# A change to a kernel

A Trainium2 kernel in raw Bass. Each change is traced through the code before it is run; then its result is given, and at the end why.

## The inputs

From the reference program:

~~~python
kernel_name = 'mk_adj_preln_d4_adj_r2_2b8be6'
~~~

The reference program's inputs, by name, type and shape:

~~~text
x: float32 [4096, 128]
adj: float32 [4096, 4096]
L0_gnn_gat_W: float32 [3, 128, 128]
L0_gnn_gat_a: float32 [3, 256, 1]
L0_gnn_edge_Wih: float32 [384, 128]
L0_gnn_edge_Whh: float32 [384, 128]
L0_gnn_edge_bih: float32 [384]
L0_gnn_edge_bhh: float32 [384]
L0_gnn_node_Wih: float32 [384, 128]
L0_gnn_node_Whh: float32 [384, 128]
L0_gnn_node_bih: float32 [384]
L0_gnn_node_bhh: float32 [384]
L1_gnn_weight: float32 [128, 128]
L1_gnn_bias: float32 [128]
L2_gnn_W: float32 [128, 128]
L2_gnn_attn_src: float32 [1, 128]
L2_gnn_attn_dst: float32 [1, 128]
L3_gnn_evals: float32 [4096]
L3_gnn_t: float32 [1]
~~~

## The kernel

This version passes the check below. Parts that the changes do not touch are left out, as marked.

~~~python
from contextlib import ExitStack, nullcontext
import concourse.bass as bass
from concourse import mybir
F32 = mybir.dt.float32
BF16 = mybir.dt.bfloat16
I32 = mybir.dt.int32
ALU = mybir.AluOpType
ACT = mybir.ActivationFunctionType
AX = mybir.AxisListType
P = 128
N = 4096
C = 128
T = N // P
CH = 512
Q = N // CH
B = CH // P
G = T // B
SLOT = B * CH
HALF = N // 2
HEADS = 3
N_LOADS = 18
STEPS = 2 * T
HRING = 5
FAR = 3e38
BIG = 1e30
FAR_UNIT = 2.0 ** 64
STEEP = 2.0 ** 126
# ... lines 28 to 35 left out
class Chain:
    def __init__(self, engine, sem):
        self.engine, self.sem, self.at, self.n = engine, sem, 0, 0
# ... lines 39 to 45 left out
    def enter(self, i, per):
        self.kept, self.per = self.at + self.n, per
        self.at, self.n = i * per + self.kept, 0
    def leave(self, times):
        assert self.n == self.per, (self.n, self.per)
        self.at, self.n = self.kept + times * self.per, 0
class Count:
    def __init__(self):
        self.at, self.n = 0, 0
# ... lines 55 to 57 left out
    def enter(self, i, per):
        self.kept, self.per = self.at + self.n, per
        self.at, self.n = i * per + self.kept, 0
    def leave(self, times):
        assert self.n == self.per, (self.n, self.per)
        self.at, self.n = self.kept + times * self.per, 0
def s_flat(s, i):
    return s[:, 3 * i:3 * i + 3, :].rearrange("p a t -> p (a t)")
def build(nc, x, adj, adjT, diag, gatW, gatWT, gata, wih, whh, bih, bhh, w1, bias1, w2, att_s, att_d,
          evals, t_in, ident_in, notI_in, sel_in, out):
    PASS_EDGES, PASS_MAX, PASS_HYP, PASS_GATMAX, PASS_SPEC, PASS_BACK = range(6)
    used = [8 * p + 8 * (p > PASS_MAX) for p in range(6)]
    ctx = ExitStack()
    with ctx:
# ... lines 72 to 76 left out
        arena = sb("arena", [P, 189 * 256])
        def at(kb, *dims, dt=F32):
            n = 1
            for d in dims:
                n *= d
            words = n if dt == F32 else n // 2
            start = int(kb * 256)
            v = arena[:, start:start + words]
            if dt != F32:
                v = v.bitcast(dt)
            if len(dims) == 1:
                return v
            names = "abcd"[:len(dims)]
            return v.rearrange(f"p ({' '.join(names)}) -> p {' '.join(names)}", **dict(zip(names, dims)))
        ring = [at(8 * s, SLOT) for s in range(G)]
        ring_all = at(0, G * SLOT)
        groups = [r.rearrange("p (b i) -> p b i", b=B) for r in ring]
        X = at(64, T, C)
        R = 80
# ... lines 96 to 104 left out
        V, VR = at(R + 90, T, 2 * HEADS), at(R + 91, T, 2 * HEADS)
# ... lines 106 to 108 left out
        sup_c = at(R + 107, CH)
        rows = at(R + 80, P)[0:HEADS * T, :]
        e_bc = at(R + 32, 2 * HEADS, HALF)
        no_edge, not_positive_edge = (at(R + 80 + 4 * i, HALF, dt=BF16) for i in range(2))
        signed_e = at(R + 88, HALF)
        logits = [at(R + 16, HALF), at(R + 24, HALF), at(R + 96, HALF)]
# ... lines 115 to 117 left out
        probs = [at(o, HALF) for o in probs_at]
        nm_at = ((R + 16, R + 24, R + 8), (40, 48, 56))
        nm_bc = [[at(o, HALF) for o in row] for row in nm_at]
        supT = at(R + 32, N)
        attT = [at(R + 8, HALF), at(R + 56, HALF)]
# ... lines 123 to 125 left out
        junk = at(R + 86, B, C)
        M1 = at(R + 32, T, C)
        TMP = at(R + 48, T, C)
        ACC = at(R + 64, T, C)
        chunk = at(R + 80, CH)
        src_bc = at(R + 16, N)
# ... lines 132 to 138 stand in the diff
        den_c = at(R + 106, CH)
        gat_p = [at(R + o, HALF) for o in (16, 24, 82, 90)]
        ident = sb("ident", [P, P])
        not_i = sb("not_i", [P, P], BF16)
        sel = sb("sel", [P, 8])
        wx = [sb(f"wih{i}", [P, 3 * C]) for i in range(2)]
# ... lines 145 to 153 left out
        dg = sb("dg", [P, T])
# ... lines 155 to 159 left out
        nmx = sb("nmx", [P, G * HEADS])
        nmf = sb("nmf", [P, 3, HEADS * T])
        s = sb("s", [P, 19, T])
        s4 = sb("s4", [P, 13, B])
        bn, mv = sb("bn", [P, B, 6]), sb("mv", [P, B, 2])
        ln = sb("ln", [P, 4, B])
        ones = sb("ones", [P, 1])
        sup_d = nc.dram_tensor("sup_d", (P, CH + N), F32, kind="Internal").ap()
# ... lines 168 to 173 stand in the diff
            squares_ready dve_chain signed_chain plain_chain edges_scaled blocks_cleared edge_cols_copied
            ln_var ln_sd h_ready tiles_turned turn_copied u_ready v_ready v_copied v19_ready masks_ready diagonal_ready
            support_copied support_stored edges_summed edges_ready edges_stored edge_cols_turned flag_ready
            e_broadcast logits_ready logits_used row_max_final den_scaled den_ready nm_turned nm_rows_ready
            nm_stored hw_ready hw_copied probs_ready probs_free heads_ready exponents_ready att_copied
# ... lines 179 to 186 stand in the diff
        loaded = [sem(f"tile_loaded{i}") for i in range(G)]
        gat_loaded = [sem(f"gat_loaded{i}") for i in range(G)]
        nm_loaded = [sem(f"nm_loaded{i}") for i in range(2)]
        heads_loaded = [sem(f"heads_loaded{i}") for i in range(HRING)]
        cells_loaded = [sem(f"cells_loaded{i}") for i in range(Q // 2)]
        x_loaded = [sem(f"x_loaded{i}") for i in range(4)]
        freed = [sem(f"tile_freed{i}") for i in range(G)]
        x_v = x.rearrange("(t p) c -> p t c", p=P)
        out_v = out.rearrange("(t p) c -> p t c", p=P)
        natural = adj.rearrange("(r p) j -> p r j", p=P)
        streams = {PASS_EDGES: adjT, PASS_HYP: adjT, PASS_SPEC: adj, PASS_BACK: adjT}
        def diagonal_blocks(slot):
            step = CH + P
            return arena[:, slot * SLOT:slot * SLOT + B * step].rearrange("p (b k) -> p b k", k=step)[:, :, 0:P]
        def settle(engine, name):
            engine.sem_inc(S[name], 1)
        block = ctx.enter_context(nc.Block())
        @block.sync
# ... lines 205 to 212 stand in the diff
                sp.dma_start(dst, src).then_inc(S["first_loaded"], 16)
            for g in range(G):
                sp.sem_inc(freed[g], 1)
            for p in range(6):
                if p == PASS_MAX:
                    v = adjT.rearrange("(t p) i -> p t i", p=P)
                    for half in range(2):
                        with sp.Fori(0, 4) as i:
                            for g in range(G):
                                n = used[p] + half * 8 + g // 4 + 1
                                for slot, dst, src in (
                                        (g % 4, ring[g % 4], natural[:, bass.ds(i * G + g, 1), half * HALF:(half + 1) * HALF]
                                         .rearrange("p r j -> p (r j)")),
                                        (4 + g % 4, groups[4 + g % 4], v[:, B * g:B * g + B, bass.ds(i * CH + half * 4 * CH, CH)])):
                                    sp.wait_ge(freed[slot], i * 2 + n)
                                    sp.dma_start(dst, src).then_inc(loaded[slot], 16)
                    for n in range(STEPS):
                        half, t, slot = n // T, n % T, n % HRING
                        if n < HRING:
                            sp.wait_ge(freed[slot], used[PASS_HYP] + 1)
                        else:
                            sp.wait_ge(S["heads_ready"], HEADS * (n - HRING + 1))
                        sp.dma_start(ring[slot], adjT[t * P:(t + 1) * P, half * HALF:(half + 1) * HALF])\
# ... lines 236 to 247 stand in the diff
                            sp.wait_ge(freed[slot], used[PASS_SPEC] + 1)
                        else:
                            sp.wait_ge(S["gat_w_ready"], n - G + 1)
                        sp.dma_start(ring[slot], adjT[t * P:(t + 1) * P, half * HALF:(half + 1) * HALF])\
                            .then_inc(gat_loaded[slot], 16)
                else:
                    v = streams[p].rearrange("(t p) i -> p t i", p=P)
                    if p == PASS_SPEC:
                        for g in range(G):
                            sp.wait_ge(S["gat_w_ready"], STEPS - G + g + 1)
                            sp.dma_start(groups[g], v[:, B * g:B * g + B, 0:CH]).then_inc(loaded[g], 16)
                    with sp.Fori(1 if p == PASS_SPEC else 0, Q) as q:
                        for g in range(G):
                            load(p, q, g, v[:, B * g:B * g + B, bass.ds(q * CH, CH)])
        @block.gpsimd
        def _(pool):
            pool.memset(ones[:], 1.0).then_inc(S["ones_ready"], 1)
            for name, n in (("logits_used", 3), ("probs_free", 4)):
                for _ in range(n):
                    pool.engine_nop().then_inc(S[name], 1)
            loads = [(sel[:], sel_in), (gw, gatW), (w1s[:], w1), (w2s[:], w2),
                     (avec[:, 0, :], bias1), (avec[:, 1, :], att_s), (avec[:, 2, :], att_d),
                     (dg[:], diag), (ev[:], evals), (tv[:], t_in)]
# ... lines 271 to 273 left out
            for dst, src in loads:
                pool.dma_start(dst, src).then_inc(S["const_loaded"], 16)
            pool.wait_ge(S["turn_copied"], G)
            pool.dma_start(hT_d, HT).then_inc(S["hT_stored"], 16)
# ... lines 278 to 283 left out
            def broadcast(first_row, half, place, signal):
                for h in range(HEADS):
                    pool.dma_start(e_bc[:, place * HEADS + h, :],
                                   e_d[first_row + h, half * HALF:(half + 1) * HALF].partition_broadcast(P))\
                        .then_inc(S[signal], 16)
            broadcast(0, 0, 0, "e_broadcast")
            with pool.If(any_negative):
                broadcast(HEADS, 0, 1, "second_broadcast")
            with pool.Else():
                broadcast(0, 1, 1, "second_broadcast")
            for half in range(2):
                if half:
                    with pool.If(any_negative):
                        pool.wait_ge(S["logits_ready"], 4 * G * HEADS)
# ... lines 298 to 309 stand in the diff
            pool.dma_start(nm_d, rows[:]).then_inc(S["nm_stored"], 16)
            pool.wait_ge(S["nm_stored"], 16)
            pool.wait_ge(S["logits_used"], 2 * T * HEADS + 3)
            nm_v = nm_d.rearrange("(h t) p -> h (t p)", h=HEADS)
            for half in range(2):
                for h in range(HEADS):
                    if half == 0 and h == HEADS - 1:
                        pool.wait_ge(S["hw_turned"], G)
                    if half == 1:
                        pool.wait_ge(freed[5 + h], used[PASS_HYP] + 1)
                    pool.dma_start(nm_bc[half][h], nm_v[h, half * HALF:(half + 1) * HALF].partition_broadcast(P))\
                        .then_inc(nm_loaded[half], 16)
            pool.wait_ge(S["probs_free"], HEADS * T + 4)
            pool.wait_ge(S["hT_stored"], 16)
# ... lines 324 to 326 left out
            pool.wait_ge(S["probs_free"], HEADS * STEPS + 4)
            pool.wait_ge(S["support_stored"], 16 * Q)
            for i in range(Q // 2):
                pool.dma_start(supT[:, pieces[i]], sup_d[:, CH + 2 * i * CH:CH + 2 * (i + 1) * CH]).then_inc(cells_loaded[i], 16)
# ... lines 331 to 337 left out
            for half, signal in enumerate(("src_broadcast", "src_second_broadcast")):
                pool.dma_start(src_bc[:, half * HALF:(half + 1) * HALF],
# ... lines 340 to 345 left out
            for piece, signal in ((slice(0, HALF), "first_dst_loaded"), (slice(HALF, N), "dst_loaded")):
                for h in range(2):
                    pool.dma_start(dst_all[h][:, piece], dst_v[h, piece].partition_broadcast(P)).then_inc(S[signal], 16)
            pool.memset(den_c, 0.0).then_inc(S["den_cleared"], 1)
            with pool.Fori(0, Q) as q:
                pool.wait_ge(S["ready_to_store"], q + 1)
                settle(pool, "pool_settled")
                pool.dma_start(out_v[:, bass.ds(q * B, B), :], X[:, bass.ds(q * B, B), :]).then_inc(S["out_stored"], 16)
            pool.wait_ge(S["out_stored"], 16 * Q)
        @block.tensor
        def _(pe):
            pe.wait_ge(S["first_loaded"], 64)
            pe.wait_ge(S["ones_ready"], 1)
            turned = [0]
            def turn(l):
                for k in range(G):
# ... lines 362 to 364 left out
                    for b in range(B):
                        last = pe.transpose(banks[turned[0] % 2][:, b * P:(b + 1) * P], H[:, B * k + b, :], ident[:])
# ... lines 367 to 378 left out
            def product(p, u, stationary, grows=None):
                def product_chunk(q, grows):
                    for g in range(G):
                        pe.wait_ge(loaded[g], q * 16 + 16 * (used[p] + 1))
                        if grows:
                            pe.wait_ge(grows[0], grows[1] + g + 1)
                        for b in range(B):
                            last = pe.matmul(banks[0][:], stationary[:, B * g + b, :], groups[g][:, b, :],
                                             start=(g == 0 and b == 0), stop=(g == G - 1 and b == B - 1))
                        last.then_inc(freed[g], 1)
# ... lines 389 to 391 left out
                with pe.Fori(1 if grows else 0, Q) as q:
# ... lines 393 to 414 left out
            with pe.Fori(0, Q) as q:
                for g in range(G):
# ... lines 417 to 423 left out
                    last.then_inc(freed[g], 1)
                pe.wait_ge(S["sums_copied"], q * 2 + 2)
            def add_parts(q, i):
                part = sums[:, bass.ds(q * CH, CH)]
                pe.matmul(banks[2 * i][0:4, :], sel[:, 0:4], part, start=True, stop=True)
                pe.matmul(banks[2 * i + 1][0:3, :], sel[:, 4:7], part, start=True, stop=True).then_inc(S["edges_summed"], 1)
# ... lines 430 to 443 left out
            pe.sem_inc(S["support_copied"], 1)
            for q in range(Q):
                pe.wait_ge(S["support_copied"], q + 1)
                for g in range(G):
                    pe.wait_ge(loaded[4 + g % 4], 16 * (used[PASS_MAX] + 2 * q + g // 4 + 1))
                    if g == q:
                        pe.wait_ge(S["diagonal_ready"], q + 1)
# ... lines 451 to 453 left out
                    last.then_inc(freed[4 + g % 4], 1)
            pe.wait_ge(S["den_ready"], 2)
            pe.transpose(banks[0][0:HEADS * T, 0:P], nmf[:, 2, :], ident[:]).then_inc(S["nm_turned"], 1)
            pe.wait_ge(S["support_copied"], Q + 1)
# ... lines 458 to 482 left out
            def gates(q, cell):
# ... lines 484 to 491 left out
                half, part = q // B, slice(q % B * CH, (q % B + 1) * CH)
# ... lines 493 to 525 left out
            def hyperbolic(q, first):
                if not first:
                    pe.wait_ge(S["chunk_evacuated"], q)
                for g in range(G):
# ... lines 530 to 535 left out
                    pe.wait_ge(loaded[g], q * 16 + 16 * (used[PASS_HYP] + 1))
# ... lines 537 to 539 left out
                    last.then_inc(freed[g], 1)
# ... lines 541 to 547 left out
            pe.transpose(banks[2][0:T, 0:P], s[:, 9, :], ident[:]).then_inc(S["gat_cols_turned"], 1)
# ... lines 549 to 561 left out
            def turn_denominators(half):
                pe.wait_ge(S["den_out"], half + 1)
                if half:
                    pe.wait_ge(S["acc_used"], half)
                for k in range(B):
                    last = pe.transpose(banks[4][:, k * P:(k + 1) * P], den_c[:, k * P:(k + 1) * P], ident[:])
                last.then_inc(S["den_turned"], 1)
            for n in range(STEPS):
# ... lines 570 to 575 left out
                pe.wait_ge(S["gat_w_ready"], n + 1)
# ... lines 577 to 582 left out
                for b in range(B):
                    last = pe.matmul(banks[den_banks[half]][32 * b:32 * b + 1, :], ones[:], buf[:, b * CH:(b + 1) * CH],
                                     start=first, stop=end)
                last.then_inc(S["gat_w_free"], 1)
# ... lines 587 to 593 left out
        def _(act):
# ... lines 595 to 601 left out
            def evacuate(q, p, u):
                act.wait_ge(freed[G - 1], q + (used[p] + 2))
# ... lines 604 to 616 left out
            with act.Fori(0, Q) as q:
                act.wait_ge(freed[G - 1], q + 2)
                act.activation(sums[0:VC, bass.ds(q * CH, CH)], banks[3][0:VC, :], ACT.Copy).then_inc(S["sums_copied"], 1)
                act.activation(sums[NEG0:NEG0 + VC, bass.ds(q * CH, CH)], banks[4][NEG0:NEG0 + VC, :], ACT.Copy)\
                    .then_inc(S["sums_copied"], 1)
            for q in range(Q):
# ... lines 623 to 625 left out
                act.activation(slope_p[q % 2][0:4, :], banks[2 * (q % 2)][0:4, :], ACT.Copy, scale=SLOPE)\
                    .then_inc(S["edges_sloped"], 1)
                act.activation(slope_m[q % 2][0:3, :], banks[2 * (q % 2) + 1][0:3, :], ACT.Copy, scale=SLOPE)\
# ... lines 629 to 640 left out
            row_tanh(s, 14, 14)
            for part in range(4):
                with act.Fori(0, 2) as i:
                    for g in range(G):
                        if g % 2 == 0:
                            slot = (g + 1) % 4
                            act.wait_ge(loaded[slot], i * 32 + 16 * (used[PASS_MAX] + 4 * part + (g + 1) // 4 + 1))
# ... lines 648 to 653 stand in the diff
                            k = HEADS * g + h
                            act.wait_ge(S["logits_ready"], i * (G * HEADS) + (2 * part * G * HEADS + k + 1))
                            col = DEN.rearrange("p a n -> p (a n)")[:, bass.ds(i * (G * HEADS) + (2 * part * G * HEADS + k), 1)]
                            act.activation(logits[k % 3], logits[k % 3], ACT.Exp, bias=nmx[:, k:k + 1], scale=-1.0,
                                           accum_out=col).then_inc(S["logits_used"], 1)
                        if g in (1, 6):
                            with act.If(i) if part == 0 else nullcontext():
                                if g == 1:
                                    act.wait_ge(freed[G - 1], i * 2 + (used[PASS_MAX] + 4 * part + 1))
                                    act.activation(sup_c, banks[2][:], ACT.Copy).then_inc(S["support_copied"], 1)
                                else:
                                    act.wait_ge(S["support_stored"], i * 16 + 2 * part * 16)
                                    settle(act, "act_settled")
            act.wait_ge(freed[G - 1], used[PASS_HYP] + 1)
            act.activation(sup_c, banks[2][:], ACT.Copy).then_inc(S["support_copied"], 1)
            act.wait_ge(S["row_max_final"], 1)
            act.activation(s_flat(s, 0), s_flat(s, 0), ACT.Exp).then_inc(S["den_scaled"], 1)
# ... lines 671 to 676 stand in the diff
                act.wait_ge(S["hw_ready"], t + 1)
                act.activation(hW[:, t, :], banks[1 + t % 2][:, 0:HEADS * C], ACT.Copy).then_inc(S["hw_copied"], 1)
            act.wait_ge(S["flag_ready"], 1)
            signed = act.value_load(flag_i[NEG0:NEG0 + 1, 0:1], min_val=0, max_val=1)
            def copy_heads(half):
                act.wait_ge(S["probs_free"], HEADS * T * (half + 1) + 4)
                for b in range(B):
                    last = act.activation(attT[half][:, b * CH:(b + 1) * CH], banks[B * half + b][:], ACT.Copy, scale=1.0 / HEADS)
                last.then_inc(S["att_copied"], 1)
            for k in range(HEADS * STEPS):
# ... lines 687 to 692 left out
                else:
# ... lines 694 to 696 left out
                    act.activation(probs[k % 4], arena[:, bass.ds(signed * (own - plain) + plain, HALF)], ACT.Relu,
                                   bias=ecol[:, t, 7:8], scale=-1.0).then_inc(S["depths_ready"], 1)
                    act.wait_ge(S["depths_ready"], k // HEADS + 1)
                    act.activation(probs[k % 4], probs[k % 4], ACT.Exp, scale=-1.0).then_inc(S["probs_ready"], 1)
# ... lines 701 to 703 left out
            def scale_chunk(q):
# ... lines 705 to 707 left out
                for b in range(B):
                    last = act.activation(x_add[:, b * C:(b + 1) * C], banks[3][:, b * C:(b + 1) * C], ACT.Copy,
                                          scale=dg[:, B * q + b:B * q + b + 1])
                last.then_inc(S["gru_scaled"], 1)
            def relu_chunk(q):
                act.wait_ge(S["ln_factors"], q + 1)
                for b in range(B):
                    t = B * q + b
                    last = act.activation(H[:, t, :], X[:, t, :], ACT.Relu, bias=ln[:, 2, b:b + 1], scale=ln[:, 1, b:b + 1])
# ... lines 717 to 727 left out
            for q in range(Q):
                for cell in range(2):
# ... lines 730 to 733 left out
                    act.activation(gr[cell], bank[0][:], ACT.Tanh, bias=bsum[:, cell, 0:1], scale=0.5).then_inc(S["gate_r"], 1)
                    act.activation(gz[cell], bank[1][:], ACT.Tanh, bias=bsum[:, cell, 1:2], scale=0.5).then_inc(S["gate_z"], 1)
# ... lines 736 to 740 left out
                    act.activation(gn[cell], gt[cell], ACT.Tanh, bias=bi[:, cell, 2:3]).then_inc(S["gate_n"], 1)
# ... lines 742 to 769 left out
            with act.Fori(0, Q) as q:
                for c, per in ((roots, 2), (tanhs, 2), (logs, 1)):
                    c.enter(q, per)
# ... lines 773 to 779 left out
                root(2, q)
                act.wait_ge(S["tiles_turned"], q + (2 * G + 1))
                act.activation(hT4, banks[5][:], ACT.Copy).then_inc(S["turn_copied"], 1)
                act.wait_ge(S["mx_done"], q + (G + 1))
                act.activation(M2[:, bass.ds(q * B, B), :].rearrange("p b c -> p (b c)"), banks[6][:], ACT.Copy)\
                    .then_inc(S["mx_copied"], 1)
            for c in (roots, tanhs, logs):
# ... lines 787 to 804 stand in the diff
            act.wait_ge(S["first_dst_loaded"], 32)
            def slopes(n):
                half, t = n // T, n % T
                if n >= 4:
                    act.wait_ge(S["gat_w_free"], n - 3)
                if n == T:
                    act.wait_ge(S["dst_loaded"], 32)
                act.activation(gat_p[n % 4], dst_all[1][:, half * HALF:(half + 1) * HALF], ACT.Identity, scale=1.0,
                               bias=s[:, 8, t:t + 1]).then_inc(S["gat_slope_ready"], 1)
            def copy_out(half):
                act.wait_ge(S["gat_w_free"], T * (half + 1))
# ... lines 816 to 820 left out
            def copy_denominators(half):
                if half:
                    act.wait_ge(S["den_turned"], half)
                else:
                    act.wait_ge(S["den_cleared"], 1)
                for b in range(B):
                    last = act.activation(den_c[32 * b:32 * b + 1, :], banks[(4, 1)[half]][32 * b:32 * b + 1, :], ACT.Copy)
                last.then_inc(S["den_out"], 1)
# ... lines 829 to 832 left out
            def store_denominators(half):
                act.wait_ge(S["den_turned"], half + 1)
# ... lines 835 to 838 left out
            for n in range(STEPS):
                if n + 2 < STEPS:
                    slopes(n + 2)
                act.wait_ge(S["gat_logit_ready"], n + 1)
                act.activation(gat_p[n % 4], gat_p[n % 4], ACT.Exp).then_inc(S["gat_exp_ready"], 1)
# ... lines 844 to 856 left out
            with act.Fori(0, Q // 2) as qq:
                for q in (qq * 2, qq * 2 + 1):
                    act.wait_ge(S["exp_in"], q + 1)
                    flat = TMP[:, bass.ds(q * B, B), :].rearrange("p b c -> p (b c)")
                    act.activation(flat, flat, ACT.Exp).then_inc(S["exp_out"], 1)
            with act.Fori(0, Q // 2) as qq:
                for q in (qq * 2, qq * 2 + 1):
                    root(3, q)
                    act.wait_ge(S["ln_factors"], q + (Q + 1))
                    for b in range(B):
                        x_row, h_row = (a[:, bass.ds(q * B + b, 1), :].rearrange("p b c -> p (b c)") for a in (X, H))
                        last = act.activation(h_row, x_row, ACT.Relu, bias=ln[:, 2, b:b + 1], scale=ln[:, 1, b:b + 1])
                    last.then_inc(S["h_ready"], 1)
                    act.wait_ge(S["h_ready"], q + (3 * G + 1))
            act.wait_ge(S["exp_in"], Q + 1)
            act.activation(s[:, 7, :], s[:, 7, :], ACT.Exp).then_inc(S["exp_out"], 1)
            act.wait_ge(S["exp_out"], Q + 1)
            with act.Fori(0, Q) as q:
                evacuate(q, PASS_SPEC, 2)
                for b in range(B):
                    last = act.activation(M1[:, bass.ds(q * B + b, 1), :].rearrange("p b c -> p (b c)"),
                                          banks[1][:, b * C:(b + 1) * C], ACT.Copy,
                                          scale=s[:, 7, :][:, bass.ds(q * B + b, 1)])
                last.then_inc(S["chunk_stored"], 1)
            with act.Fori(0, Q) as q:
                evacuate(q, PASS_BACK, 3)
                act.wait_ge(S["ready_to_store"], q + 1)
                settle(act, "act_settled")
        @block.vector
        def _(dve):
# ... lines 887 to 889 left out
            def sc(i):
                return s[:, i, :]
            def ts(o, a, s1, s2, op0, op1=ALU.bypass):
                ch(v.tensor_scalar(o, a, s1, s2, op0, op1) if s2 is not None else v.tensor_scalar(o, a, s1, None, op0))
            def tt(o, a, b_, op):
                ch(v.tensor_tensor(o, a, b_, op))
# ... lines 896 to 936 left out
            for part in range(3):
                src = V if part == 0 else VR
                dst = V19[:, :, 1 + 6 * part:7 + 6 * part]
# ... lines 940 to 942 left out
                else:
                    v.tensor_copy(dst, src).then_inc(S["v19_ready"], 1)
            dve.wait_ge(S["first_loaded"], 64)
            for q in range(Q):
                for g in range(G):
                    dve.wait_ge(loaded[g], q * 16 + 16)
                    if q == g:
                        d = diagonal_blocks(g)
                        ch(v.tensor_tensor(d, d, not_i[:].unsqueeze(1).broadcast_to([P, B, P]), ALU.mult))
                    if g >= 2:
                        dve.wait_ge(freed[g - 2], q + 2)
                    else:
                        dve.wait_ge(freed[g + 6], q + 1)
                    v.tensor_scalar(mask_pos[g % 2], groups[g], 0.0, None, ALU.is_gt).then_inc(S["masks_ready"], 1)
                    v.tensor_scalar(mask_neg[g % 2], groups[g], 0.0, None, ALU.is_lt)\
                        .then_inc(S["masks_ready"], 1)
            dve.wait_ge(S["const_loaded"], 16 * N_LOADS)
            dve.wait_ge(freed[G - 1], Q + 1)
# ... lines 961 to 982 left out
            ts(flag[at_count, :], flag[at_count, :], 1.0, None, ALU.min)
# ... lines 984 to 993 left out
            def artanh(s_, a, o):
                x_, x2, lg, se = (s_[:, i, :] for i in (9, 10, 11, 12))
                ts(x_, s_[:, a, :], CLIP, None, ALU.min)
                ts(lg, x_, -1.0, 1.0, ALU.mult, ALU.add)
# ... lines 998 to 1001 left out
                ts(se, x2, 1.0 / 17, None, ALU.mult)
# ... lines 1003 to 1005 left out
                ts(x2, x_, 0.25, None, ALU.is_lt)
                tt(se, se, x2, ALU.mult)
                ts(x2, x_, 0.25, 0.5, ALU.is_ge, ALU.mult)
# ... lines 1009 to 1015 left out
            ts(bsum[:], bsum[:], 0.5, None, ALU.mult)
# ... lines 1017 to 1019 left out
            ts(sc(13), sc(13), TINY, None, ALU.max)
            tanhed(v.tensor_copy(sc(14), sc(13)))
            ts(sc(14), sc(14), MAXNORM, None, ALU.min)
# ... lines 1023 to 1026 left out
            dve.wait_ge(S["hT_stored"], 16)
            dve.wait_ge(S["logits_used"], 3)
            def maxima_part(part, link, signed):
                half, on_diagonal = part // 2, part in (0, 3)
                if part % 2 == 0 and signed:
                    dve.wait_ge(S["e_broadcast"], 16 * HEADS * (half + 1))
                    dve.wait_ge(S["second_broadcast"], 16 * HEADS * (half + 1))
# ... lines 1034 to 1040 stand in the diff
                            dve.wait_ge(loaded[k % 4], i * 32 + 16 * (used[PASS_MAX] + 4 * part + k // 4 + 1))
                            if on_diagonal:
                                settle(dve, "dve_settled")
                                d = ring_all[:, bass.ds(i * (G * P) + (k % 4 * SLOT + k * P), P)]
                                v.tensor_tensor(d, d, not_i[:], ALU.mult).then_inc(S["blocks_cleared"], 1)
                        if on_diagonal:
                            dve.wait_ge(S["blocks_cleared"], i * G + (2 * G * half + g + 1))
                        if g % 2:
# ... lines 1049 to 1055 stand in the diff
                            if signed:
                                if h:
                                    dve.wait_ge(S["logits_ready"], i * (G * HEADS) + (2 * part * G * HEADS + k))
                                link(v.scalar_tensor_tensor(signed_e, half_rows, 0.0, e_bc[:, HEADS + h, :],
                                                            ALU.is_lt, ALU.mult))
                                link(v.tensor_tensor(signed_e, signed_e, e_row, ALU.add))
                                e_row = signed_e
                            dve.wait_ge(S["logits_used"], i * (G * HEADS) + (2 * part * G * HEADS + k + 1))
                            settle(dve, "dve_settled")
                            v.tensor_tensor_reduce(logits[k % 3], mask, e_row, FAR_UNIT, FAR,
                                                   ALU.add, ALU.min, nmx[:, k:k + 1]).then_inc(S["logits_ready"], 1)
                        dve.wait_ge(S["logits_ready"], i * (G * HEADS) + (2 * part * G * HEADS + HEADS * g + HEADS))
                        v.sem_inc(freed[g % 4], 1)
                    col = NM.rearrange("p a n -> p (a n)")[:, bass.ds(i * (G * HEADS) + 2 * part * G * HEADS, G * HEADS)]
                    link(v.tensor_copy(col, nmx[:]))
                link.leave(2)
            with dve.If(any_negative):
                for part in range(4):
                    maxima_part(part, signed_chain, True)
            with dve.Else():
                for part in range(4):
                    maxima_part(part, plain_chain, False)
# ... lines 1078 to 1100 left out
            ts(ecol[:, :, 7], ecol[:, :, HEADS - 1], -1.0, None, ALU.mult)
            def begin_tile(n, link):
                half, t, tile = n // T, n % T, ring[n % HRING]
# ... lines 1104 to 1106 left out
                if t // (T // 2) == half:
                    d = tile[:, t % (T // 2) * P:(t % (T // 2) + 1) * P]
                    link(v.tensor_tensor(d, d, not_i[:], ALU.mult))
            def exponents(k, link, signed):
                n, h = k // HEADS, k % HEADS
                half, t, buf, last = n // T, n % T, probs[k % 4], h == HEADS - 1
                if h == 0:
                    begin_tile(n, link)
                if last and not signed:
                    return
                dve.wait_ge(S["probs_free"], k + 1)
                if signed:
                    link(v.tensor_scalar(buf, ring[n % HRING], 0.0, ecol[:, t, 4 + h:5 + h], ALU.is_lt, ALU.mult))
# ... lines 1120 to 1123 left out
                    link(shifted)
                v.tensor_scalar(buf, buf if signed else nm_bc[half][h], ecol[:, t, h:h + 1], 0.0, ALU.add, ALU.min)\
                    .then_inc(S["exponents_ready"], 1)
            def heads_pass(link, signed):
                if not signed:
                    v.sem_inc(S["last_exponents_ready"], STEPS)
                for k in range(2):
                    exponents(k, link, signed)
                for k in range(HEADS * STEPS):
                    dve.wait_ge(S["probs_ready"], k + 1)
                    v.tensor_tensor(probs[k % 4], probs[k % 4], ring[k // HEADS % HRING], ALU.mult)\
                        .then_inc(S["heads_ready"], 1)
                    if k + 2 < HEADS * STEPS:
                        exponents(k + 2, link, signed)
            with dve.If(any_negative):
# ... lines 1139 to 1174 left out
            for k in range(G):
                tiles = slice(B * k, B * k + B)
                dve.wait_ge(S["mx_copied"], k + 1)
                tt(TMP[:, tiles, :], M1[:, tiles, :], avec[:, 3, :].unsqueeze(1).broadcast_to([P, B, C]), ALU.mult)
# ... lines 1179 to 1182 left out
            ts(sc(4), sc(4), TINY, None, ALU.max)
            ts(sc(6), sc(6), TINY, None, ALU.max)
# ... lines 1185 to 1187 left out
            ts(sc(8), sc(8), MAXNORM, None, ALU.min)
            over(s, 7, 8, 6)
            tt(sc(9), sc(17), sc(7), ALU.mult)
            ts(sc(9), sc(9), 2.0, 1.0, ALU.mult, ALU.add)
            tt(sc(10), sc(8), sc(8), ALU.mult)
            ts(sc(11), sc(9), y2, None, ALU.add)
            tt(sc(11), sc(11), sc(7), ALU.mult)
            ts(sc(13), sc(10), y2, None, ALU.mult)
            tt(sc(13), sc(13), sc(9), ALU.add)
            ts(sc(13), sc(13), TINY, None, ALU.max)
            ts(sc(10), sc(10), -1.0, 1.0, ALU.mult, ALU.add)
# ... lines 1199 to 1208 left out
            ts(sc(4), sc(4), TINY, None, ALU.max)
            ts(sc(5), sc(4), MAXNORM, None, ALU.min)
# ... lines 1211 to 1214 left out
            for g in range(G):
                tiles = slice(B * g, B * g + B)
                def factor(i):
                    return sc(i)[:, tiles].unsqueeze(2).broadcast_to([P, B, C])
                ch.also(v.tensor_tensor(M1[:, tiles, :], M1[:, tiles, :], factor(14), ALU.mult))
                tt(TMP[:, tiles, :], avec[:, 3, :].unsqueeze(1).broadcast_to([P, B, C]), factor(15), ALU.mult)
# ... lines 1221 to 1224 left out
            def wide4(col):
                return col.unsqueeze(2).broadcast_to([P, B, C])
            with dve.Fori(0, Q) as q:
                ch.enter(q, LINKS_3)
                for c, per in ((roots, 2), (tanhs, 2), (logs, 1)):
                    c.enter(q, per)
                dve.wait_ge(S["chunk_stored"], q + 1)
                squares(c4(3), acc4, tmp4)
                ts(acc4, acc4, 0.0, None, ALU.max)
                squares(c4(5), acc4, tmp4)
                ts(c4(4), c4(4), TINY, None, ALU.max)
                tanhed(v.tensor_copy(c4(8), c4(4)))
                ts(c4(8), c4(8), MAXNORM, TINY, ALU.min, ALU.max)
# ... lines 1238 to 1240 left out
                ts(c4(5), c4(5), TINY, None, ALU.max)
                tanhed(v.tensor_copy(c4(8), c4(5)))
                ts(c4(8), c4(8), MAXNORM, None, ALU.min)
# ... lines 1244 to 1246 left out
                x4 = X[:, bass.ds(q * B, B), :]
# ... lines 1248 to 1251 left out
                m4 = M2[:, bass.ds(q * B, B), :]
                for i in range(2):
                    tt(tmp4, m4, avec[:, 1 + i, :].unsqueeze(1).broadcast_to([P, B, C]), ALU.mult)
                    ch(v.tensor_reduce(s[:, i, :][:, bass.ds(q * B, B)], tmp4, AX.X, ALU.add))
            ch.leave(Q)
            for c in (roots, tanhs, logs):
# ... lines 1258 to 1278 stand in the diff
            ts(sc(3), dg[:], 0.0, None, ALU.is_gt)
            tt(sc(3), sc(3), ecol[:, :, 3], ALU.add)
            ts(sc(3), sc(3), float(N) - 0.5, -BIG, ALU.is_gt, ALU.mult)
            tt(sc(2), sc(2), sc(3), ALU.max)
            tt(sc(4), sc(1), sc(2), ALU.subtract)
            ts(sc(5), sc(1), SLOPE, None, ALU.mult)
            v.tensor_tensor(sc(5), sc(5), sc(2), ALU.subtract).then_inc(S["gat_max_done"], 1)
            dve.wait_ge(S["first_dst_loaded"], 32)
            def scores(n):
                half, t, buf = n // T, n % T, gat_p[n % 4]
                if n == T:
                    dve.wait_ge(S["dst_loaded"], 32)
                dve.wait_ge(S["gat_slope_ready"], n + 1)
                v.scalar_tensor_tensor(buf, dst_all[0][:, half * HALF:(half + 1) * HALF], s[:, 0, t:t + 1], buf,
                                       ALU.add, ALU.max).then_inc(S["gat_logit_ready"], 1)
            scores(0)
            for n in range(STEPS):
                if n + 1 < STEPS:
                    scores(n + 1)
                dve.wait_ge(gat_loaded[n % G], 16 * (n // G + 1))
                dve.wait_ge(S["gat_exp_ready"], n + 1)
                v.scalar_tensor_tensor(gat_p[n % 4], ring[n % G], 0.0, gat_p[n % 4], ALU.is_gt, ALU.min)\
                    .then_inc(S["gat_w_ready"], 1)
            with dve.Fori(0, Q // 2) as qq:
                ch.enter(qq, 8)
                for q in (qq * 2, qq * 2 + 1):
                    tiles = bass.ds(q * B, B)
                    dve.wait_ge(S["chunk_stored"], q + (Q + 1))
                    dve.wait_ge(S["acc_used"], 2)
                    ts(c4(6), sc(6)[:, tiles], 1e-8, None, ALU.add)
                    ch(v.reciprocal(c4(6), c4(6)))
                    tt(ACC[:, tiles, :], ACC[:, tiles, :], wide4(c4(6)), ALU.mult)
                    v.tensor_scalar(TMP[:, tiles, :], ACC[:, tiles, :], 0.0, None, ALU.min).then_inc(S["exp_in"], 1)
                    ch(v.scalar_tensor_tensor(X[:, tiles, :], ACC[:, tiles, :], 0.0, X[:, tiles, :], ALU.max, ALU.add))
            ch.leave(Q // 2)
            with dve.Fori(0, Q // 2) as qq:
                ch.enter(qq, 2 * LINKS_5)
                for q in (qq * 2, qq * 2 + 1):
                    tiles = bass.ds(q * B, B)
                    dve.wait_ge(S["exp_out"], q + 1)
# ... lines 1319 to 1321 left out
            ch.leave(Q // 2)
            ts(tv[:], tv[:], 1e-8, -1.0, ALU.max, ALU.mult)
            v.tensor_scalar(sc(7), ev[:], tv[:, 0:1], None, ALU.mult).then_inc(S["exp_in"], 1)
            with dve.Fori(0, Q) as q:
                dve.wait_ge(S["chunk_turned"], q + (3 * Q + 1))
                settle(dve, "dve_settled")
                x4 = X[:, bass.ds(q * B, B), :]
                v.tensor_tensor(x4, x4, banks[1][:].rearrange("p (b c) -> p b c", b=B), ALU.add).then_inc(S["ready_to_store"], 1)
def kernel(**inputs):
# ... lines 1331 to 1337 left out
    def row(a):
        return np.ascontiguousarray(np.broadcast_to(a.reshape(1, C), (P, C)))
    not_i = np.ones((P, 15 * P), ml_dtypes.bfloat16)
    not_i[:, 7 * P:8 * P] = 1 - np.eye(P)
    sel = np.zeros((P, 8), np.float32)
    sel[0, 3] = 1
    for part in range(3):
        for h in range(HEADS):
            a1, a2 = 1 + 6 * part + 2 * h, 2 + 6 * part + 2 * h
# ... lines 1347 to 1349 left out
    arrays = {
# ... lines 1351 to 1361 left out
        "evals": cols(f["L3_gnn_evals"], T), "t_in": np.ascontiguousarray(np.broadcast_to(f["L3_gnn_t"].reshape(1, 1), (P, 1))),
        "ident": np.eye(P, dtype=np.float32), "not_i": not_i, "sel": sel,
# ... lines 1364 to 1370 left out
~~~

## The check

Each version is built for the chip and then run in the instruction-level simulator with its race detector on. The run must end, and the outputs must be finite and agree with the reference within bounds. A version can fail by a data race, a semaphore race, a deadlock, NaN or inf, wrong values, a read of memory that it has not written, or a refusal by the build. The simulator fills memory that was never written with NaN and refuses most reads of bytes that still belong to an earlier tile.

## Change 1, to the kernel above

~~~diff
--- before.py
+++ after.py
@@ -132,7 +132,7 @@
         M2 = at(R, T, C)
         acc4, tmp4, h4 = (at(R + 48 + 2 * i, B, C) for i in range(3))
         hT4 = at(R + 54, CH)
-        not_positive = [at(R + 82 + 4 * i, HALF, dt=BF16) for i in range(2)]
+        not_positive = [at(8 * slot, HALF, dt=BF16) for slot in range(G)]
         masked_src = at(R + 90, HALF)
         dst_all = [at(R + 48, N), at(R + 32, N)]
         out_c = at(R + 98, HALF)
@@ -168,6 +168,7 @@
         hT_d = nc.dram_tensor("hT_d", (P, N), F32, kind="Internal").ap()
         e_d = nc.dram_tensor("e_d", (2 * HEADS, N), F32, kind="Internal").ap()
         nm_d = nc.dram_tensor("nm_d", (HEADS * T, P), F32, kind="Internal").ap()
+        mask_d = nc.dram_tensor("mask_d", (STEPS, P, HALF), BF16, kind="Internal").ap()
         gat_d = nc.dram_tensor("gat_d", (3 * T, P), F32, kind="Internal").ap()
         names = """const_loaded edges_sloped src_second_broadcast hw_turned hw_turn_copied sums_copied
              first_dst_loaded first_loaded second_broadcast x_added gru_scaled ln_factors
@@ -179,8 +180,8 @@
             gates_done gate_r gate_z gate_n_in gate_n gru_out gru_turned mx_done mx_copied norms_ready
             norms_rooted tanh_in tanh_out log_in log_out tangent_ready chunk_evacuated chunk_turned
             chunk_stored acc_used gat_cols_turned gat_rows_ready gat_rows_stored src_broadcast gat_max_done
-            dst_loaded den_cleared gat_slope_ready gat_logit_ready gat_exp_ready gat_w_ready gat_w_free signs_ready
-            signs_used den_out den_turned exp_in exp_out ready_to_store out_stored ones_ready hT_stored
+            dst_loaded den_cleared gat_slope_ready gat_logit_ready gat_exp_ready gat_w_ready gat_w_free even_mask_ready
+            even_mask_stored odd_mask_stored den_out den_turned exp_in exp_out ready_to_store out_stored ones_ready hT_stored
             last_exponents_ready depths_ready no_edge_ready sums_cleared
             pool_settled pe_settled act_settled dve_settled""".split()
         S = {n: sem(n) for n in names}
@@ -205,8 +206,7 @@
         def _(sp):
             def load(p, i, g, src):
                 sp.wait_ge(freed[g], i + (used[p] + 1))
-                dst = ring[g] if p == PASS_GATMAX else groups[g]
-                sp.dma_start(dst, src).then_inc(loaded[g], 16)
+                sp.dma_start(groups[g], src).then_inc(loaded[g], 16)
             for k in range(4):
                 sp.dma_start(X[:, G * k:G * k + G, :], x_v[:, G * k:G * k + G, :]).then_inc(x_loaded[k], 16)
             for dst, src in ((ident[:], ident_in), (gwT, gatWT), (ga[:], gata), (not_i[:], notI_in[:, 7 * P:8 * P])):
@@ -236,12 +236,11 @@
                             .then_inc(heads_loaded[slot], 16)
                     sp.wait_ge(S["heads_ready"], HEADS * STEPS)
                 elif p == PASS_GATMAX:
-                    for half in range(2):
-                        with sp.Fori(0, 4) as i:
-                            for g in range(G):
-                                load(p, i + 4 * half, g,
-                                     natural[:, bass.ds(i * G + g, 1), half * HALF:(half + 1) * HALF]
-                                     .rearrange("p r j -> p (r j)"))
+                    sp.wait_ge(S["even_mask_stored"], 16 * (STEPS // 2))
+                    sp.wait_ge(S["odd_mask_stored"], 16 * (STEPS // 2))
+                    for n in range(STEPS):
+                        sp.wait_ge(freed[n % G], n // G + used[p] + 1)
+                        sp.dma_start(not_positive[n % G], mask_d[n]).then_inc(loaded[n % G], 16)
                     for n in range(STEPS):
                         half, t, slot = n // T, n % T, n % G
                         if n < G:
@@ -298,12 +297,22 @@
                         broadcast(0, 1, 0, "e_broadcast")
                         broadcast(HEADS, 1, 1, "second_broadcast")
                 for q in range(B * half, B * half + B):
-                    pool.wait_ge(loaded[4 + q % 4], 16 * (used[PASS_MAX] + 2 * q + q // 4 + 1))
-                    d = diagonal_blocks(4 + q % 4)
-                    pool.tensor_tensor(d, d, not_i[:].unsqueeze(1).broadcast_to([P, B, P]), ALU.mult).then_inc(S["diagonal_ready"], 1)
-                    if q:
-                        pool.wait_ge(S["support_copied"], q + 1)
-                        pool.dma_start(sup_d[:, q * CH:(q + 1) * CH], sup_c).then_inc(S["support_stored"], 16)
+                    for g in range(G):
+                        if g == q:
+                            pool.wait_ge(loaded[4 + q % 4], 16 * (used[PASS_MAX] + 2 * q + q // 4 + 1))
+                            d = diagonal_blocks(4 + q % 4)
+                            pool.tensor_tensor(d, d, not_i[:].unsqueeze(1).broadcast_to([P, B, P]), ALU.mult)\
+                                .then_inc(S["diagonal_ready"], 1)
+                        n = G * q + g
+                        if g % 2:
+                            pool.wait_ge(S["no_edge_ready"], n // 2 + 1)
+                            pool.dma_start(mask_d[n], not_positive_edge).then_inc(S["odd_mask_stored"], 16)
+                        else:
+                            pool.wait_ge(S["even_mask_ready"], n // 2 + 1)
+                            pool.dma_start(mask_d[n], no_edge).then_inc(S["even_mask_stored"], 16)
+                        if g == 2 and q:
+                            pool.wait_ge(S["support_copied"], q + 1)
+                            pool.dma_start(sup_d[:, q * CH:(q + 1) * CH], sup_c).then_inc(S["support_stored"], 16)
             pool.wait_ge(S["support_copied"], Q + 1)
             pool.dma_start(sup_d[:, Q * CH:], sup_c).then_inc(S["support_stored"], 16)
             pool.wait_ge(S["nm_rows_ready"], 1)
@@ -648,6 +657,10 @@
                             if part in (0, 3):
                                 act.wait_ge(S["blocks_cleared"], i * G + (2 * G * (part // 3) + g + 2))
                             settle(act, "act_settled")
+                            with act.If(i) if part == 0 and g == 0 else nullcontext():
+                                act.wait_ge(S["odd_mask_stored"], i * 64 + (128 * part + 8 * g))
+                                settle(act, "act_settled")
+                            settle(act, "act_settled")
                             act.activation(not_positive_edge, ring[slot], ACT.Relu, bias=ones[:], scale=-STEEP)\
                                 .then_inc(S["no_edge_ready"], 1)
                         for h in range(HEADS):
@@ -671,6 +684,8 @@
             act.activation(s_flat(s, 1), s_flat(s, 1), ACT.Exp).then_inc(S["den_scaled"], 1)
             act.wait_ge(S["den_ready"], 1)
             act.activation(nmf[:, 1, :], nmf[:, 1, :], ACT.Ln).then_inc(S["den_scaled"], 1)
+            act.wait_ge(S["even_mask_stored"], 16 * (STEPS // 2))
+            act.wait_ge(S["odd_mask_stored"], 16 * (STEPS // 2))
             act.wait_ge(S["nm_turned"], 1)
             act.activation(rows[:], banks[0][0:HEADS * T, 0:P], ACT.Copy).then_inc(S["nm_rows_ready"], 1)
             for t in range(T):
@@ -787,18 +802,6 @@
                 c.leave(Q)
             act.wait_ge(S["gat_cols_turned"], 2)
             act.activation(rows[0:T, :], banks[2][0:T, 0:P], ACT.Copy).then_inc(S["gat_rows_ready"], 1)
-            for _ in range(2):
-                act.sem_inc(S["signs_used"], 1)
-            for half in range(2):
-                with act.Fori(0, 4) as i:
-                    for g in range(G):
-                        act.wait_ge(loaded[g], i * 16 + 16 * (used[PASS_GATMAX] + 4 * half + 1))
-                        act.wait_ge(S["signs_used"], i * G + (4 * G * half + g + 1))
-                        settle(act, "act_settled")
-                        act.activation(not_positive[g % 2], ring[g], ACT.Relu, bias=ones[:], scale=-STEEP)\
-                            .then_inc(S["signs_ready"], 1)
-                        act.wait_ge(S["signs_ready"], i * G + (4 * G * half + g + 1))
-                        act.sem_inc(freed[g], 1)
             act.wait_ge(S["gat_cols_turned"], 3)
             act.wait_ge(S["gat_rows_stored"], 16)
             act.activation(rows[0:2 * T, :], banks[2][0:2 * T, 0:P], ACT.Copy).then_inc(S["gat_rows_ready"], 1)
@@ -1034,7 +1037,7 @@
                 elif part % 2 == 0:
                     dve.wait_ge(S["second_broadcast" if half else "e_broadcast"], 16 * HEADS)
                 with dve.Fori(0, 2) as i:
-                    link.enter(i, (G + 2 * G * HEADS if signed else G // 2) + 1)
+                    link.enter(i, (G // 2 + G + 2 * G * HEADS if signed else G // 2) + 1)
                     for g in range(G):
                         half_rows = ring[g % 4]
                         for k in (g, g + 1) if g % 2 == 0 else ():
@@ -1049,7 +1052,19 @@
                             dve.wait_ge(S["no_edge_ready"], i * (G // 2) + (G * part + (g + 1) // 2))
                         mask = not_positive_edge if g % 2 and not signed else no_edge
                         if mask is no_edge:
-                            link(v.tensor_scalar(no_edge, half_rows, 0.0, None, ALU.is_equal))
+                            if g % 2 == 0:
+                                settle(dve, "dve_settled")
+                                with dve.If(i) if part == 0 and g == 0 else nullcontext():
+                                    dve.wait_ge(S["even_mask_stored"], i * 64 + (128 * part + 8 * g))
+                                    settle(dve, "dve_settled")
+                                settle(dve, "dve_settled")
+                                link(v.tensor_scalar(no_edge, half_rows, 0.0, None, ALU.is_le))
+                                v.sem_inc(S["even_mask_ready"], 1)
+                            if signed:
+                                if g % 2 == 0:
+                                    dve.wait_ge(S["even_mask_stored"], i * 64 + (128 * part + 8 * g + 16))
+                                    settle(dve, "dve_settled")
+                                link(v.tensor_scalar(no_edge, half_rows, 0.0, None, ALU.is_equal))
                         for h in range(HEADS):
                             k = HEADS * g + h
                             e_row = e_bc[:, h if signed else half * HEADS + h, :]
@@ -1258,21 +1273,21 @@
                 c.leave(Q)
             ts(sc(9), sc(0), -NEAR_UNIT, None, ALU.mult)
             v.tensor_scalar(sc(8), sc(0), SLOPE, None, ALU.mult).then_inc(S["gat_cols_turned"], 1)
+            ts(sc(3), dg[:], 0.0, -1.0, ALU.is_gt, ALU.mult)
             dve.wait_ge(S["src_broadcast"], 16)
             for half in range(2):
                 if half:
                     dve.wait_ge(S["src_second_broadcast"], 16)
-                with dve.Fori(0, 4) as i:
-                    ch.enter(i, G + 1)
-                    for g in range(G):
-                        dve.wait_ge(S["signs_ready"], i * G + (4 * G * half + g + 1))
-                        settle(dve, "dve_settled")
-                        ch(v.tensor_tensor_reduce(masked_src, not_positive[g % 2], src_bc[:, half * HALF:(half + 1) * HALF],
-                                                  FAR_UNIT, FAR, ALU.add, ALU.min, nmx[:, g:g + 1]))
-                        v.sem_inc(S["signs_used"], 1)
-                    ch(v.tensor_copy(s[:, 2 + half, :][:, bass.ds(i * G, G)], nmx[:, 0:G]))
-                ch.leave(4)
-            tt(sc(2), sc(2), sc(3), ALU.min)
+                for t in range(T):
+                    g = t % G
+                    dve.wait_ge(loaded[g], 16 * (used[PASS_GATMAX] + B * half + t // G + 1))
+                    if t // (T // 2) == half:
+                        d = not_positive[g][:, t % (T // 2) * P:(t % (T // 2) + 1) * P]
+                        ch(v.scalar_tensor_tensor(d, ident[:], sc(3)[:, t:t + 1], d, ALU.mult, ALU.add))
+                    v.tensor_tensor_reduce(masked_src, not_positive[g], src_bc[:, half * HALF:(half + 1) * HALF],
+                                           FAR_UNIT, FAR, ALU.add, ALU.min, sc(4 + half)[:, t:t + 1]).then_inc(freed[g], 1)
+                    dve.wait_ge(freed[g], used[PASS_GATMAX] + B * half + t // G + 2)
+            tt(sc(2), sc(4), sc(5), ALU.min)
             tt(sc(2), sc(1), sc(2), ALU.subtract)
             ts(sc(3), sc(2), SLOPE, None, ALU.mult)
             tt(sc(2), sc(2), sc(3), ALU.max)
~~~

### Trace

1. The diff in order.
 - `not_positive`: two bf16 buffers at R+82 and R+86 become eight 4 KiB buffers at the base of the eight ring slots.
 - `mask_d`: new DRAM tensor, STEPS=64 masks of [128, 2048] bf16.
 - Semaphores: `signs_ready`, `signs_used` go; `even_mask_ready`, `even_mask_stored`, `odd_mask_stored` arrive.
 - SP: `load` loses its GATMAX case; GATMAX loads `mask_d[n]` into slot n%8.
 - Pool: the q loop gains an inner g loop storing masks; the diagonal multiply moves to g==q, the support store to g==2.
 - ACT: a wait on `odd_mask_stored` before writing `not_positive_edge`; two waits before `rows`; the sign block is removed.
 - DVE: maxima writes is_le masks, new chain length; GATMAX consumes stored masks, repairs the diagonal, reduces into s rows 4 and 5.

2. Mask numbering. SP loads `natural` row tile i*8+g for column half; part covers two i trips, so group q = 2*part+i and n = 8q+g = 32*half+t. For n=37: q=4, g=5, half 1, t=5. The GATMAX reader uses n = 32*half+t. They agree.

3. Do the ready counts match? Odd: ACT at even g writes the mask of tile g+1, four per group, 32 in all. Pool waits `no_edge_ready` n//2+1: 1 at n=1, 19 at n=37, 32 at n=63. Even: DVE increments once per even g; Pool waits 1 at n=0, 32 at n=62. They match.

4. Can a mask buffer be rewritten while its DMA reads it? DVE waits `i * 64 + (128 * part + 8 * g)` before is_le. Before tile g of group q, 4q+g/2 even masks exist, and 16 times that is 64q+8g. At q=0, g=0 the value is 0 and `dve.If(i)` skips it; at q=1, g=0 it is 64; the last is 448+48=496, for 31 masks. In the signed branch the wait of +16 holds back `is_equal`. ACT's odd wait has the same arithmetic. The Trainium skill's DMA page warns that two transfers sharing a semaphore can fill each other's count; here each next store of one parity needs a ready increment made after the previous store's full count, so one is in flight per semaphore. Closed.

5. Is `v.sem_inc(S["even_mask_ready"], 1)` a real completion signal? The Trainium skill's PSUM page warns that a sequencer increment can precede an engine's completion. The is_le goes through `link`; the chain's call body is left out. The passing code relies on it completing: `ch(v.tensor_tensor(d, ...))` is followed by an unguarded read of that tile, and the instruction exists before the chain sees it, so its wait comes after.

6. Chain length. Signed trip: 4 is_le + 8 is_equal + 2*24 + 1 copy = 61; `G // 2 + G + 2 * G * HEADS + 1` = 4+8+48+1 = 61. Plain: 4+1 = 5. Both asserts hold.

7. Does the new Pool order deadlock? At q=0 the diagonal comes at g=0, before any mask. At q=4 Pool stores masks 0 to 3, then waits for support tile 4; SP needs `freed[4]` from PE tile 0, which needs `support_copied` 5, given by ACT at g=1 of this group. Of this group's logits, that ACT step needs only those of tiles 0 and 1. At q=6 signed, DVE waits at tile 6 for its mask's store; Pool waits for support tile 6; SP needs DVE tile 2 and PE tile 2, both done without that diagonal. At q=7 PE runs tiles 0 to 6 freely, and Pool needs masks 0 to 6 only. At g=2 the support store needs ACT's g=1 copy; ACT waits for it at g=6, and masks 3 to 5 follow it on Pool with their producers running. At the half turn Pool has issued every mask of q≤3 before `logits_ready` 96. No cycle appears.

8. Last masks against later writers of R+80 to R+88. `rows` begins at R+80; ACT now waits for 512 on both stored counts before writing it. The offsets `probs_at` and the waits in the head pass's opening are left out, so another early writer cannot be excluded there. The plain maps `nm_bc` descend from `rows`, thus from these waits.

9. GATMAX counts. used = 32. SP waits `freed[n % G]` n//8+33 : 33 first, 40 last. DVE waits `loaded[g]` 16*(32+4*half+t//8+1): 528 first, 640 last; after each reduce it waits `freed` 34 to 41. The following pass needs used[SPEC]+1 = 41. Loads happen eight times per slot as before. SP's two waits for 512 also order all DRAM writes of `mask_d` before its reads. The bytes at the slot base were freed by PE in PASS_HYP.

10. Are values right on the diagonal? PASS_MAX zeroes the diagonal entries in parts 0 and 3, and both writers wait on `blocks_cleared`, so each mask holds 1 there. Parts 0 and 3 are half 0 with t 0..15 and half 1 with t 16..31, exactly `t // (T // 2) == half`. The repair adds -1 where `dg` is positive, giving 0, and leaves 1 otherwise; off the diagonal it adds zero. Off-diagonal even masks are 1 for x≤0; odd masks are Relu(1-2^126 x), the former GATMAX formula. In the plain branch is_le equals is_equal without negatives; the signed branch recomputes is_equal.

11. Operands of the repair: fp32 `ident`, fp32 per-partition scalar, bf16 mask, all in SBUF from partition 0. Chain calls order `sc(3)`, the repair and the reduce; the `freed` wait covers `masked_src` reuse. Rows 4 and 5 get all 32 columns before `tt(sc(2), sc(4), sc(5), ALU.min)`. `sc(3)` is rewritten afterwards.

12. Removed waits. ACT's next step needs `gat_cols_turned` 3 and `gat_rows_stored`, then `first_dst_loaded`. The PE lines for the third turn are left out; `gat_max_done` is incremented only after all reduces, and the removed ACT block was not the source of that signal. Thus `slopes`, writing over `src_bc` at R+16, keeps the same ordering. The retired signs semaphores have no reader in the printed lines.

13. Weighing: counts, chain lengths, numbering and the diagonal all close. The riskiest new access is the mask DMA reading `no_edge` and `not_positive_edge` while the engines move on; the stored-count waits before each rewrite and before `rows` close it, save for hidden `probs` placement. A pass is forecast, with a data race as the remaining danger.

Verdict before the run: it passes the check (chance of passing: 77 in 100).

### Result

The version passed the check.

## Why change 1 passed

A near version failed with a data race:

~~~text
RaceCondition: Single-core race (core 0)
WRITE(arena) without proper synchronization with prior op READ(arena) that updates even_mask_stored to 512, but this WRITE only waited on even_mask_stored >= 496. The prior op is SDMA packets on SWDGE queue 0 (qPoolDynamic) engines 0,1,2,3,4,5,6,7,8,9,10,11,12,13,14,15 (#96 on engine 0).
Prior Instruction I-1188 :  PL DMACopy wait:S[even_mask_ready]>=32 out=[dt.bfloat16@mask_d_set+16252928:[[2048, 128], [1, 2048]]] in=[dt.bfloat16@arena_set+81920:[[96768, 128], [1, 2048]]] queue=qPoolDynamic mode=Copy oob_is_err=True cce_op=AluOpType.bypass single_packet=False ant_dge_precooked=False  update:S[even_mask_stored]+=16
[cut]
~~~

From that version to this one:

~~~diff
--- before.py
+++ after.py
@@ -657,6 +657,8 @@
                             if part in (0, 3):
                                 act.wait_ge(S["blocks_cleared"], i * G + (2 * G * (part // 3) + g + 2))
+                            settle(act, "act_settled")
                             with act.If(i) if part == 0 and g == 0 else nullcontext():
                                 act.wait_ge(S["odd_mask_stored"], i * 64 + (128 * part + 8 * g))
+                                settle(act, "act_settled")
                             settle(act, "act_settled")
                             act.activation(not_positive_edge, ring[slot], ACT.Relu, bias=ones[:], scale=-STEEP)\
@@ -683,4 +685,6 @@
             act.wait_ge(S["den_ready"], 1)
             act.activation(nmf[:, 1, :], nmf[:, 1, :], ACT.Ln).then_inc(S["den_scaled"], 1)
+            act.wait_ge(S["even_mask_stored"], 16 * (STEPS // 2))
+            act.wait_ge(S["odd_mask_stored"], 16 * (STEPS // 2))
             act.wait_ge(S["nm_turned"], 1)
             act.activation(rows[:], banks[0][0:HEADS * T, 0:P], ACT.Copy).then_inc(S["nm_rows_ready"], 1)
@@ -1050,6 +1054,8 @@
                         if mask is no_edge:
                             if g % 2 == 0:
+                                settle(dve, "dve_settled")
                                 with dve.If(i) if part == 0 and g == 0 else nullcontext():
                                     dve.wait_ge(S["even_mask_stored"], i * 64 + (128 * part + 8 * g))
+                                    settle(dve, "dve_settled")
                                 settle(dve, "dve_settled")
                                 link(v.tensor_scalar(no_edge, half_rows, 0.0, None, ALU.is_le))
~~~

The easiest place to break is the last even mask. `no_edge` and `rows` both start at `R + 80`, and in the plain branch the store of mask 62 on Pool's queue may, as far as the waits show, still be reading `no_edge` after the maxima end. In the plain branch DVE's own last wait, `i * 64 + (128 * part + 8 * g)` with part 3, i 1, g 6, is 64 + 384 + 48 = 496, which covers 31 even stores. The 32nd raises the count to 512, and nothing later in that branch's maxima waits for it; only the signed branch does, through its wait with `8 * g + 16`. In the passing version ACT waits `S["even_mask_stored"], 16 * (STEPS // 2)` = 512 before `act.activation(rows[:], ...)`, with a twin wait for the odd masks.

The near version lacks those two lines. Its message names I-1188, the read with source offset 81920: in bf16 elements that is 163840 bytes, or 160 KiB, which is `R + 80`. The destination offset 16252928 is 62 times 128 * 2048, so it is mask 62. The write "only waited on even_mask_stored >= 496". The message cuts off the writer; `rows` is likely. The rule comes from the message: a write over a DMA's source must be ordered after that DMA's read, which here its full count shows. The Trainium skill's DMA page gives the same ground: only the full increment means completion. The added `settle` lines are not tied to this message.

The trace in hindsight. Step 8 decided it: it placed `rows` on the mask buffers at R+80 and found ACT's waits for 512. Step 4's 496 for 31 masks is the number the near version's message prints. Recounted: 61 and 5 links in step 6, 528 to 640 and 34 to 41 in step 9.

Step 5 rested on the chain's left-out call body, step 8 on the hidden `probs_at`, and step 12 on left-out PE lines. The pass settles, for the checker, step 8's doubt about an early writer in the head pass, and steps 5 and 12 for this run; it shows nothing of the chip.

To carry over. When a change adds DMA stores out of a reused on-chip buffer, check the last store as well as the steady loop: the next tensor placed at those bytes must be ordered after that last store, here by a wait for the final full count, 512 and not the loop's last 496.
